# A change to a kernel

A Trainium2 kernel in raw Bass. Each change is traced through the code before it is run; then its result is given, and at the end why.

## The inputs

From the reference program:

~~~python
kernel_name = 'mk_adaln_d1_jaxref_r4_f00bca'
_drawn_inputs = setup_inputs
def setup_inputs(seed: int=0):
    np.random.seed(seed)
    _w = jnp.asarray
    def _L0_attn_setup():
        import jax, jax.numpy as jnp
        import numpy as np
        EPS = 1e-08
        def _combine(c1, c2):
            a1, b1 = c1
            a2, b2 = c2
            return (a1 * a2, a2 * b1 + b2)
        key = jax.random.key(seed)
        ks = jax.random.split(key, 5)
        B, S, D = (4, 512, 256)
        H = 2 * D
        x = jax.random.normal(ks[0], (B, S, D), dtype=jnp.float32)
        rms_scale = jnp.ones((D,), dtype=jnp.float32)
        split_scale = jax.random.uniform(ks[1], (D,), dtype=jnp.float32)
        W_K = jax.random.normal(ks[2], (D, H), dtype=jnp.float32) * D ** (-0.5)
        W_ugg = jax.random.normal(ks[3], (D, 3 * H), dtype=jnp.float32) * D ** (-0.5)
        W_out = jax.random.normal(ks[4], (H, D), dtype=jnp.float32) * H ** (-0.5)
        return {'x': x, 'rms_scale': rms_scale, 'split_scale': split_scale, 'W_K': W_K, 'W_ugg': W_ugg, 'W_out': W_out}
    _L0_attn_in = _L0_attn_setup()
    def _L0_ffn_setup():
        import jax, jax.numpy as jnp
        import numpy as np
        N_EMBED = 256
        FFN_HIDDEN = 1024
        NUM_EXPERTS = 8
        TOP_K = 2
        key = jax.random.key(seed)
        ks = jax.random.split(key, 8)
        d, f, E = (N_EMBED, FFN_HIDDEN, NUM_EXPERTS)
        s_d = 1.0 / np.sqrt(d)
        s_f = 1.0 / np.sqrt(f)
        return {'x': jax.random.normal(ks[0], (2, 512, d), dtype=jnp.float32), 'Wg': jax.random.uniform(ks[1], (d, E), jnp.float32, -s_d, s_d), 'bg': jax.random.uniform(ks[2], (E,), jnp.float32, -s_d, s_d), 'W1': jax.random.uniform(ks[3], (E, d, f), jnp.float32, -s_d, s_d), 'b1': jax.random.uniform(ks[4], (E, f), jnp.float32, -s_d, s_d), 'W2': jax.random.uniform(ks[5], (E, f, d), jnp.float32, -s_f, s_f), 'b2': jax.random.uniform(ks[6], (E, d), jnp.float32, -s_f, s_f)}
    _L0_ffn_in = _L0_ffn_setup()
    _L0_c = _w((lambda *s: np.random.randn(*s).astype(np.float32) * 0.05)(4, 256))
    _L0_wmod = _w((lambda *s: np.random.randn(*s).astype(np.float32) * 0.05)(256, 6 * 256) * 256 ** (-0.5))
    _d = {'L0_attn_x': _L0_attn_in['x'], 'L0_attn_rms_scale': _L0_attn_in['rms_scale'], 'L0_attn_split_scale': _L0_attn_in['split_scale'], 'L0_attn_W_K': _L0_attn_in['W_K'], 'L0_attn_W_ugg': _L0_attn_in['W_ugg'], 'L0_attn_W_out': _L0_attn_in['W_out'], 'L0_ffn_Wg': _L0_ffn_in['Wg'], 'L0_ffn_bg': _L0_ffn_in['bg'], 'L0_ffn_W1': _L0_ffn_in['W1'], 'L0_ffn_b1': _L0_ffn_in['b1'], 'L0_ffn_W2': _L0_ffn_in['W2'], 'L0_ffn_b2': _L0_ffn_in['b2'], 'L0_c': _L0_c, 'L0_wmod': _L0_wmod}
    _x0 = _d['L0_attn_x']
    _d['L0_attn_x'] = jax.random.normal(jax.random.fold_in(jax.random.key(seed), 1), (4, 1024, 256), dtype=_x0.dtype)
    del _x0
    return _d
def setup_inputs(seed=0):
    import zlib
    import numpy as np
    out = dict(_drawn_inputs(seed))
    spreads = {'L0_attn_rms_scale': (1.0, 0.6)}
    factors = {'L0_attn_split_scale': 4.433,
     'L0_attn_W_K': 8.0,
     'L0_ffn_bg': 8.0,
     'L0_ffn_b1': 25.42,
     'L0_ffn_b2': 8.0}
    for name, (base, spread) in spreads.items():
        noise = np.random.default_rng([zlib.crc32(name.encode()), seed]).standard_normal(out[name].shape)
        drawn = base * np.exp(spread * noise) if base else spread * noise
        out[name] = jnp.asarray(drawn.astype(out[name].dtype))
    for name, factor in factors.items():
        out[name] = (out[name] * factor).astype(out[name].dtype)
    return out
~~~

## The kernel

This version passes the check below. Parts that the changes do not touch are left out, as marked.

~~~python
from contextlib import ExitStack
import concourse.bass as bass
from concourse import mybir
F32 = mybir.dt.float32
F32R = mybir.dt.float32r
BF16 = mybir.dt.bfloat16
I32 = mybir.dt.int32
ALU = mybir.AluOpType
ACT = mybir.ActivationFunctionType
AX = mybir.AxisListType.X
D = 256
H = 512
E = 8
# ... lines 14 to 16 left out
TE = 256
MW = 8
DW = D + MW
NG = 8
NB = 4
TOK = NG * T
CAP = TOK
MAGIC = 0x5F3759DF
NE0, NE = 5, 8
SPARE = E * CAP + E * 256
SENT = 16 * 8
KINDS = (("k_ready", 0), ("in_gated", 2), ("scanned", 1), ("o_gated", 3))
X_LOADED = ("x_loaded0", "x_loaded1", "x_loaded2")
SEMAPHORES = (
    "x_loaded0", "x_loaded1", "x_loaded2", "wk_loaded", "wugg_loaded", "wout_loaded", "wmod_loaded", "wmod2_loaded",
    "vec_loaded", "gate_loaded", "b2_loaded0", "b2_loaded1", "const_made", "iota_made", "vec_turned", "vec_copied", "c_sigmoid",
    "c_silu", "scale_made", "mod_made", "mod0_copied", "mod_copied", "mod_guarded", "mod_written", "mod_loaded0",
    "mod_loaded1", "mod_loaded2", "zero_made", "pads_zeroed", "w_high", "w_low", "wout_gated",
    "x_stats", "x_scaled", "h_ready", "h_squared", "rms_ready", "xn_ready", "xn_turned", "xn_high", "xn_low",
    "hx_ready", "main_done", "in_gated", "k_ready", "out_gated", "u_gated", "w_ready", "scanned",
    "o_gated", "projected", "x2_ready", "x2_stored0", "x2_stored1",
    "x2_summed", "x2_mean", "x2_squared", "x2_stats", "x2_scaled", "x2_scaled_last", "h2_ready", "h2_ready_last", "h2_turned", "h2t_copied", "logits_done",
# ... lines 39 to 45 stand in the diff
def build(nc, x, rms, split, W_K, W_ugg, W_out, Wg, bg, W1, b1, W2, b2, c, wmod, out):
    x_rows = x.rearrange("b s d -> (b s) d")
    out_rows = out.rearrange("b s d -> (b s) d")
    Xd = nc.dram_tensor("disp_x", (SPARE + 128, DW), F32, kind="Internal").ap()
    Xm = Xd.rearrange("r (q c) -> (r q) c", c=MW)
    modd = nc.dram_tensor("mod_rows", (NB, 6 * D), F32, kind="Internal").ap()
    def rows(t, g):
        return t[g * T:(g + 1) * T, :].rearrange("(j p) d -> p j d", p=128)
    with ExitStack() as ctx:
        def sb(stack, name, shape, dt=F32):
            return stack.enter_context(nc.sbuf_tensor(name, shape, dt))
        h2all = sb(ctx, "h2all", [128, 4 * NG, DW])
        wraw0 = sb(ctx, "wraw", [128, 4096])
        mb = sb(ctx, "mb", [128, 3, 6 * D])
        x2b = sb(ctx, "x2b", [128, 2, 4, D])
        ident = sb(ctx, "ident", [128, 128])
        upper = sb(ctx, "upper", [128, 128], BF16)
        ones = sb(ctx, "ones", [128, 128], BF16)
        zcol = sb(ctx, "zcol", [128, 1])
# ... lines 65 to 109 left out
        tp = [ctx.enter_context(nc.psum_tensor(f"tp{i}", [128, 512], F32)) for i in range(2)]
        mm = [ctx.enter_context(nc.psum_tensor(f"mm{i}", [128, 512], F32)) for i in range(4)]
# ... lines 112 to 117 left out
        nom = sb(ctx, "nom", [128, 2])
# ... lines 119 to 137 left out
        fh = sb(ctx, "fh", [128, 2, TE], F32R)
        fl = sb(ctx, "fl", [128, 2, TE], F32R)
        gbr = sb(ctx, "gbr", [128, 2, D])
        with ExitStack() as mixing:
            WH = sb(mixing, "WH", [128, 2, 2048], F32R)
            WL = sb(mixing, "WL", [128, 2, 2048], F32R)
            xh[1] = sb(mixing, "xh1", [128, 2, T], F32R)
            xl[1] = sb(mixing, "xl1", [128, 2, T], F32R)
            xb[1] = sb(mixing, "xb1", [128, 4, D])
            hb[2] = sb(mixing, "hb2", [128, 4, D])
            ob = sb(mixing, "ob", [128, T])
            og = sb(mixing, "og", [128, 2, T])
            sqk = sb(mixing, "sqk", [128, 4, D])
            wog[1] = sb(mixing, "wog1", [128, 4, D])
            hb[3] = sb(mixing, "hb3", [128, 4, D])
            kb = sb(mixing, "kb", [128, 4, T + 1])
            sgi = sb(mixing, "sgi", [128, 2, T])
            cy = sb(mixing, "cy", [128, 4])
        SH[1] = sb(ctx, "SH1", [128, 4096], F32R)
        SL[1] = sb(ctx, "SL1", [128, 4096], F32R)
        hl = sb(ctx, "hl", [128, NF, TE], F32R)
# ... lines 159 to 164 stand in the diff
        mtmp = x2f[0:NB, 6 * D:8 * D].rearrange("p (a d) -> p a d", a=2)
        h2f = h2all[:, :, :].rearrange("p a d -> p (a d)")
        wmod_sb = h2f[:, 0:12 * D].rearrange("p (c n) -> p c n", c=2)
        zfill = h2all[:, 31, :]
        wraw = [wraw0[:, :], h2f[:, 0:4096]]
        wat = wraw[0].rearrange("p (c n) -> p c n", c=2)
        em8 = iof[:, 0:32].rearrange("p (j e) -> p j e", j=4)
        ebase = iof[:, 32:64].rearrange("p (j e) -> p j e", j=4)
        thr = iof[:, 64:176].rearrange("p (e m) -> p e m", e=E)
        tq = iof[:, 176:178]
        nom0 = iof[:, 178:180]
        p32 = iof[:, 196:204].rearrange("p (h i) -> p h i", h=2)
        fills = iof[:, 204:207]
        rowsT = tp[0][:, :].rearrange("p (k t) -> p k t", k=2)
        dump = iof[:, 180:196].rearrange("p (j e) -> p j e", j=2)
        S = {name: ctx.enter_context(nc.semaphore("s_" + name)) for name in SEMAPHORES}
        own = {"dve_a": 0, "dve_b": 0, "dve_c": 0, "act_own": 0, "pool_own": 0}
        def past(e, name, n):
            if n > 0:
# ... lines 184 to 222 left out
        def split_high(e, n, q):
# ... lines 224 to 226 left out
            done = S["split_high1" if q < 4 else "split_high2"]
            if q < 4 and n >= 2:
                e.tensor_copy(SH[n % 2][:, r], wraw[n % 2][:, r]).then_inc(done, 1)
            else:
                e.activation(SH[n % 2][:, r], wraw[n % 2][:, r], ACT.Copy).then_inc(done, 1)
        def split_low(e, n, q):
            r = slice(q * 512, (q + 1) * 512)
            e.wait_ge(S["split_high1" if q < 4 else "split_high2"], 4 * n + q % 4 + 1)
            e.tensor_tensor(SL[n % 2][:, r], wraw[n % 2][:, r], SH[n % 2][:, r].bitcast(F32), ALU.subtract)\
                .then_inc(S["split_low1" if q < 4 else "split_low2"], 1)
        def split_done(e, n):
            e.wait_ge(S["split_low1"], 4 * (n + 1))
            e.wait_ge(S["split_low2"], 4 * (n + 1))
        def counts_of(e):
            rs = [e.alloc_register(f"counts{h}") for h in range(2)]
            for h in range(2):
                e.reg_load(rs[h], kpk[0:1, h:h + 1])
            return rs
        def count_of(e, rs, n):
            k, half = (e.alloc_register(f"{name}{n}") for name in ("tiles", "half"))
            e.reg_alu(half, rs[n // (E // 2)], 5 * (n % (E // 2)), ALU.logical_shift_right)
            e.reg_alu(k, half, 1, ALU.logical_shift_right)
            e.reg_alu(k, k, 15, ALU.bitwise_and)
            e.reg_alu(half, half, 1, ALU.bitwise_and)
# ... lines 251 to 260 stand in the diff
        def counter(e, engine, names):
            now = dict.fromkeys(names, 0)
            rl = {}
            def grow(name, by):
                if rl:
                    e.reg_add(rl[name], rl[name], by)
                else:
                    now[name] += by
            def due(name, by=0):
                if by:
                    grow(name, by)
                if rl:
                    e.wait_ge(S[name], rl[name])
                    if engine in ("pool", "sp"):
                        e.sem_inc(S["tick_" + engine], 1)
                elif now[name]:
                    e.wait_ge(S[name], now[name])
            def to_registers():
                for name in names:
                    r = e.alloc_register(f"{engine}_{name}")
                    e.reg_mov(r, now[name])
                    rl[name] = r
            return due, grow, to_registers
# ... lines 284 to 287 left out
        def sp_program(e):
            def load_w1(n):
                raw = wraw[n % 2]
                e.dma_start(raw[:, 0:2048].rearrange("p (c n) -> p c n", c=2),
                            W1[n].rearrange("(c p) n -> p c n", p=128)).then_inc(S[f"raw_loaded{n % 2}"], 16)
            def load_w2(n):
                raw = wraw[n % 2]
# ... lines 295 to 320 left out
            for n in range(E):
                e.dma_start(Xd[n * CAP:n * CAP + 128, :], zfill).then_inc(S["pads_zeroed"], 16)
# ... lines 323 to 328 left out
            load_w1(0)
# ... lines 330 to 333 left out
            for g in range(NG):
# ... lines 335 to 340 left out
                if g == NG - 1:
                    e.wait_ge(S["sent0"], 4 * SENT)
                    load_w1(1)
# ... lines 344 to 346 left out
            r_pos, r_at, r_last, r_end, r_spare = (e.alloc_register("sp_" + k) for k in ("pos", "at", "last", "end", "spare"))
            r_late = [e.alloc_register("sp_late0"), e.alloc_register("sp_late1")]
            due, grow, to_registers = counter(e, "sp", ("rows_turned", "meta_copied"))
            def rows_at(n):
                e.reg_alu(r_at, r_pos, r_last, ALU.min)
                e.reg_add(r_at, r_at, n * CAP)
                e.reg_add(r_pos, r_pos, 128)
                return Xd[bass.ds(e.snap(r_at, min_val=0, max_val=E * CAP - 128), 128), :]
            def early_rows():
                e.reg_alu(r_at, r_pos, r_last, ALU.min)
                e.reg_alu(r_at, r_at, r_spare, ALU.max)
                e.reg_add(r_pos, r_pos, 128)
                return Xd[bass.ds(e.snap(r_at, min_val=0, max_val=SPARE), 128), :]
            def load(n):
                for j in range(2):
                    e.dma_start(xin[:, j, :], rows_at(n)).then_inc(S["rows_loaded"], 16)
            def early_load():
                for j in range(2):
                    e.dma_start(xin[:, j, :], early_rows()).then_inc(S["rows_loaded"], 16)
            def bound(q):
                e.reg_load(r_end, boundi[0:1, q:q + 1])
                e.reg_add(r_last, r_end, -128)
                e.reg_alu(r_spare, r_last, 31, ALU.arith_shift_right)
                e.reg_alu(r_spare, r_spare, SPARE, ALU.bitwise_and)
            e.reg_mov(r_pos, 0)
            e.wait_ge(S["first_bound"], 1)
            bound(0)
            e.wait_ge(S["sent0"], 4 * SENT)
            e.wait_ge(S["sent4"], SENT)
            e.wait_ge(S["pads_sent0"], 32)
            e.wait_ge(S["main_done"], 16 * (NG - 1))
            early_load()
            store_x2(NG - 1)
            for i in range(1, NE):
                e.reg_alu(r_pos, r_pos, r_end, ALU.min)
                due("rows_turned", 1)
                due("meta_copied", 1)
                if i == 3:
                    e.wait_ge(S["second_bound"], 1)
                    e.wait_ge(S["sent5"], SENT)
                    bound(1)
                if i == NE0:
                    e.reg_mov(r_late[0], r_pos)
                    bound(2)
                    e.reg_add(r_end, r_end, CAP)
# ... lines 392 to 401 stand in the diff
                    e.wait_ge(S["x2_stored0"], 16 * (NG // 2))
                    e.wait_ge(S["x2_stored1"], 16 * (NG // 2))
                    e.dma_start(b2b[:, 1:E, :].rearrange("p e d -> p (e d)"),
                                b2[1:E, :].rearrange("e d -> (e d)").partition_broadcast(128)).then_inc(S["b2_loaded1"], 16)
            e.reg_alu(r_pos, r_pos, r_end, ALU.min)
            e.reg_add(r_late[1], r_pos, -CAP)
            e.reg_mov(r_pos, r_late[0])
            e.wait_ge(S["counts_ready"], 1)
            e.reg_load(r_last, nmint[0:1, 0:1])
            e.wait_ge(S["sent6"], 2 * SENT)
            e.wait_ge(S["counts_ready"], 2)
            ks = counts_of(e)
            to_registers()
            for n in range(E):
                if n == 1:
                    e.wait_ge(S["pads_done"], 1)
                if n:
                    e.reg_load(r_last, nmint[0:1, n:n + 1])
                    e.reg_mov(r_pos, r_late[1] if n == 1 else 0)
                def tile(first, parts):
# ... lines 422 to 434 stand in the diff
            for j in range(2):
                e.dma_start(xin[:, j, :], Xd[0:128, :]).then_inc(S["rows_loaded"], 16)
        def pool_program(e):
            e.memset(ident[:, :], 0.0).then_inc(S["const_made"], 1)
            e.memset(upper[:, :], 1.0).then_inc(S["const_made"], 1)
            e.memset(ones[:, :], 1.0).then_inc(S["const_made"], 1)
            e.memset(zcol[:, :], 0.0).then_inc(S["const_made"], 1)
            e.wait_ge(S["const_made"], 4)
            e.affine_select(out=ident[:, :], in_=ident[:, :], compare_op=ALU.not_equal, fill=1.0, base=0,
                            pattern=[[-1, 128]], channel_multiplier=1).then_inc(S["const_made"], 1)
            e.affine_select(out=upper[:, :], in_=upper[:, :], compare_op=ALU.is_gt, fill=0.0, base=0,
                            pattern=[[1, 128]], channel_multiplier=-1).then_inc(S["const_made"], 1)
            e.memset(csum[:, :], 0.0).then_inc(S["const_made"], 1)
            e.memset(zfill, 0.0).then_inc(S["zero_made"], 1)
            e.iota(ioi[:, 0:32].rearrange("p (j e) -> p j e", j=4), [[0, 4], [1, E]], base=-8,
                   channel_multiplier=0).then_inc(S["iota_made"], 1)
            e.iota(ioi[:, 32:64].rearrange("p (j e) -> p j e", j=4), [[0, 4], [CAP, E]], base=0,
                   channel_multiplier=0).then_inc(S["iota_made"], 1)
            e.iota(ioi[:, 64:176].rearrange("p (e m) -> p e m", e=E), [[0, E], [TE, 14]], base=2 * TE,
                   channel_multiplier=0).then_inc(S["iota_made"], 1)
            e.iota(ioi[:, 176:178], [[128, 2]], base=-127, channel_multiplier=1).then_inc(S["iota_made"], 1)
            e.iota(ioi[:, 180:196].rearrange("p (j e) -> p j e", j=2), [[128, 2], [256, E]], base=E * CAP,
                   channel_multiplier=1).then_inc(S["iota_made"], 1)
            for i in range(E // 2):
                e.memset(p32[:, :, i], float(32 ** i)).then_inc(S["iota_made"], 1)
            e.iota(ioi[:, 178:180], [[128, 2]], base=0, channel_multiplier=0).then_inc(S["iota_made"], 1)
            for i in range(3):
                e.memset(iof[:, 204 + i:205 + i], float((i + 1) * TE)).then_inc(S["iota_made"], 1)
            e.memset(bounds[:, 0:1], 0.0).then_inc(S["iota_made"], 1)
            e.memset(bounds[:, 6:7], float(CAP)).then_inc(S["iota_made"], 1)
# ... lines 465 to 520 left out
            def ln2_modulate_half(half):
                g = NG - 1
                b = g // 2
                e.wait_ge(S["x2_scaled_last"], half + 1)
                hv = h2all[:, 4 * g + 2 * half:4 * g + 2 * half + 2, 0:D]
                link(e, e.tensor_tensor(hv, hv, bc(mod(b, 4), 2), ALU.mult), "pool_own")
                e.tensor_tensor(hv, hv, bc(mod(b, 3), 2), ALU.add).then_inc(S["h2_ready_last"], 1)
            def send(g, half):
# ... lines 529 to 533 left out
                for j in range(4 * g + 2 * half, 4 * g + 2 * half + 2):
# ... lines 535 to 565 left out
            due, grow, to_registers = counter(e, "pool", ("y_ready", "meta_copied", "y_sent0", "y_sent1", "gb_loaded"))
# ... lines 567 to 581 left out
            def add_second():
                due("y_sent0", 16)
                add(1)
                grow("y_sent1", 16)
# ... lines 586 to 606 left out
            with e.If_ne(r_few, 0):
# ... lines 608 to 613 left out
            to_registers()
            for n in range(E):
                def tile(first, parts):
                    if first and n + 1 < E:
                        e.wait_ge(S["split_low1"], 4 * (n + 2))
                        e.wait_ge(S["split_low2"], 4 * (n + 1) + 1)
                        for q in range(5, 8):
                            split_low(e, n + 1, q)
                    add_first()
                    if parts == 2:
                        due("y_ready", 1)
                    gather()
                    if parts == 2:
                        add_second()
                    else:
                        grow("y_sent0", 16)
                if n:
                    tile(True, 2)
                more_tiles(e, ks, n, tile)
            due("gb_loaded", 32)
# ... lines 634 to 640 stand in the diff
                e.wait_ge(S["scale_made"], 1)
                e.activation(WH[:, k, cols], wat[:, k, cols], ACT.Copy, scale=sv[:, k:k + 1]).then_inc(S["w_high"], 1)
            def mod_rows(n):
                e.wait_ge(S["mod_made"], n + 3)
                e.activation(modr[:, n * 512:(n + 1) * 512], mm[n][0:NB, :], ACT.Copy).then_inc(S["mod_copied"], 1)
            def ln1_scale(g):
                e.wait_ge(S["x_stats"], g + 1)
                past(e, "x2_ready", g - 3)
                for j in range(4):
                    i = e.activation(hb[g % 4][:, j, :], xb[g % 3][:, j, :], ACT.Identity,
                                     scale=rsn[:, g % 2, 0, j:j + 1], bias=rsn[:, g % 2, 1, j:j + 1])
                i.then_inc(S["x_scaled"], 1)
            def ln1_square(g):
                e.wait_ge(S["h_ready"], g + 1)
                past(e, "rms_ready", g - 1)
                past(e, "h_squared", g)
                for j in range(4):
                    i = e.activation(sqj[:, j, :], hb[g % 4][:, j, :], ACT.Square, accum_out=ss[:, g % 2, j:j + 1])
                i.then_inc(S["h_squared"], 1)
            def ln1_xn(g):
                e.wait_ge(S["rms_ready"], g + 1)
                past(e, "xn_turned", 2 * g)
                for j in range(4):
                    i = e.activation(xnb[:, j, :], hb[g % 4][:, j, :], ACT.Copy, scale=rin[:, g % 2, j:j + 1])
                i.then_inc(S["xn_ready"], 1)
            def xn_high(g):
                for k in range(2):
                    e.wait_ge(S["xn_turned"], 2 * g + k + 1)
                    past(e, "main_done", 16 * (g - 1))
                    e.activation(xh[g % 2][:, k, :], tp[k][:, :], ACT.Copy).then_inc(S["xn_high"], 1)
            def gates_in(g, hc):
# ... lines 672 to 674 left out
                link(e, e.activation(kb[:, hc, 0:1], kb[:, hc, T:T + 1] if g % 2 else zcol[:, :], ACT.Copy), "act_own")
                e.wait_ge(S["main_done"], 4 * n + 1)
                e.activation(kb[:, hc, 1:T + 1], mm[0][:, :], ACT.Sigmoid).then_inc(S["k_ready"], 1)
                e.wait_ge(S["main_done"], 4 * n + 2)
                past(e, "u_gated", n - 1)
                e.activation(sgi[:, n % 2, :], mm[1][:, :], ACT.Sigmoid).then_inc(S["in_gated"], 1)
            def gate_out(g, hc):
                n = 4 * g + hc
                e.wait_ge(S["main_done"], 4 * n + 4)
                e.activation(mm[3][:, :], mm[3][:, :], ACT.Sigmoid).then_inc(S["out_gated"], 1)
# ... lines 685 to 699 left out
            def ln2_scale_half(half):
                g = NG - 1
                e.wait_ge(S["x2_stats"], NG)
                for j in range(2 * half, 2 * half + 2):
# ... lines 704 to 706 left out
                if half:
                    e.sem_inc(S["x2_scaled"], 1)
            def h2t_copy(g):
                past(e, "logits_done", g)
                for k in range(2):
                    e.wait_ge(S["h2_turned"], 2 * g + k + 1)
                    e.activation(h2T[:, k, :], tp[k][:, :], ACT.Copy).then_inc(S["h2t_copied"], 1)
            def h2t_copy_half(g, half):
                past(e, "logits_done", g)
                e.wait_ge(S["h2_turned"], 2 * g + half + 1)
                e.activation(h2T[:, :, half * 256:(half + 1) * 256], tp[1][:, :].rearrange("p (k t) -> p k t", k=2), ACT.Copy)\
                    .then_inc(S["h2t_copied"], 1)
            def gate_sigmoid(g):
                e.wait_ge(S["gate_diff"], g + 1)
                past(e, "weights_ready", g)
                if g < NG - 2:
                    e.activation(sgw[:, :, :], exw[:, :, :], ACT.Sigmoid).then_inc(S["gate_sigmoid"], 1)
                else:
                    e.activation(sgw[:, :, :], exw[:, :, :], ACT.Tanh, scale=0.5).then_inc(S["gate_sigmoid"], 1)
# ... lines 726 to 731 stand in the diff
            e.activation(vT[:, :], tp[0][:, 0:76], ACT.Copy).then_inc(S["vec_copied"], 1)
            e.wait_ge(S["vec_copied"], 1)
            e.activation(sgc[:, :], vT[:, 68:76], ACT.Sigmoid).then_inc(S["c_sigmoid"], 1)
            ln1_scale(0)
            weights_high(0, 0)
            weights_high(0, 1)
            mod_rows(0)
            ln1_square(0)
            weights_high(1, 0)
            weights_high(1, 1)
            ln1_xn(0)
            mod_rows(1)
            mod_rows(2)
            xn_high(0)
            for g in range(NG):
                gates_in(g, 0)
                if g >= 2:
                    h2t_copy(g - 2)
                gate_out(g, 0)
# ... lines 751 to 792 left out
            def gelu(n, f, parts):
                c_ = slice(0, 128 * parts)
                due("layer1_done", 1)
                due("layer2_done", 1)
                bias = vT[:, n * NF + f:n * NF + f + 1]
                e.activation(hh[:, f, c_], mm[f % 4][:, c_], ACT.Gelu_apprx_tanh, bias=bias)
                e.activation(mm[f % 4][:, c_], mm[f % 4][:, c_], ACT.Gelu_apprx_tanh, bias=bias)\
# ... lines 800 to 816 left out
                    if i == 1 and f == 2:
                        gate_sigmoid(g - 1)
                    if i == 1 and f == 6:
                        h2t_copy_half(g, 0)
                    if i == 2 and f == 0:
                        h2t_copy_half(g, 1)
                    if i == 3 and f == 0:
                        gate_sigmoid(g)
                    if i == 1 and f in (4, 5):
                        split_high(e, 1, f)
                    if i == 2 and f in (2, 4):
                        split_high(e, 1, 5 + f // 2)
                    if i == 2 and f == 6:
                        split_high(e, 1, 0)
                    if i == 3 and f in (2, 4, 6):
                        split_high(e, 1, f // 2)
                high_rows()
            e.wait_ge(S["counts_ready"], 2)
            ks = counts_of(e)
# ... lines 836 to 841 stand in the diff
                            split_high(e, n + 1, f)
                    high_rows()
                if n:
# ... lines 845 to 851 stand in the diff
                e.wait_ge(S["w_low"], 4)
                if n == 0:
                    e.wait_ge(S["mod_copied"], 3)
                    e.wait_ge(S["mod0_copied"], 2)
                for q in range(2 * part, 2 * part + 2):
                    emptied, kind = KINDS[q]
                    past(e, emptied, n)
                    c0 = kind * H + hc * 128
                    for k in range(2):
                        for t, (a, b) in enumerate(((WH, xh), (WH, xl), (WL, xh))):
                            i = e.matmul(mm[q][:, :], a[:, k, c0:c0 + 128], b[g % 2][:, k, :],
                                         start=(k == 0 and t == 0), stop=(k == 1 and t == 2))
                    i.then_inc(S["main_done"], 1)
            def main(g, hc):
                main_part(g, hc, 0)
                main_part(g, hc, 1)
            def turn_xn(g):
                e.wait_ge(S["xn_ready"], g + 1)
                e.wait_ge(S["vec_copied"], 1)
# ... lines 871 to 896 left out
            def turn_h2_half(g, half):
                if g == NG - 1:
                    e.wait_ge(S["h2_ready_last"], half + 1)
# ... lines 900 to 902 left out
                e.wait_ge(S["h2t_copied"], 2 * g + half)
                for k in range(2):
                    for j in range(2):
                        i = e.transpose(tp[1][:, k * 256 + j * 128:k * 256 + (j + 1) * 128],
                                        h2all[:, 4 * g + 2 * half + j, k * 128:(k + 1) * 128], ident[:, :])
# ... lines 908 to 928 left out
                if g in (NG - 3, NG - 2):
                    i = e.matmul(at_base(g), ones[:, :], csum[:, :], start=True, stop=True, skip_group_check=True)
                if g == NG - 1:
                    for j in range(4):
                        e.matmul(at_totals(), ones[:, :], selb[:, j, :], start=(j == 0), stop=False, skip_group_check=True)
                    i = e.matmul(at_totals(), ones[:, :], csum[:, :], start=False, stop=True, skip_group_check=True)
                i.then_inc(S["ranked"], 1)
            def turn():
                due("rows_loaded", 32)
                for k in range(2):
                    for j in range(2):
                        i = e.transpose(rowsT[:, k, j * 128:(j + 1) * 128], xin[:, j, k * 128:(k + 1) * 128], ident[:, :])
                i.then_inc(S["rows_turned"], 1)
            def layer1(n, f):
                w1h, w1l = (t[n % 2][:, 0:2048].rearrange("p (c n) -> p c n", c=2) for t in (SH, SL))
                if f >= 4:
                    due("hidden_low", 1)
                for k in range(2):
                    for t, (a, b) in enumerate(((w1h, fh), (w1h, fl), (w1l, fh))):
# ... lines 948 to 953 stand in the diff
                    due("hidden_low", 1)
                for j in range(parts):
                    for t, (a, b) in enumerate(((hh, w2h), (hh, w2l), (hl, w2h))):
                        i = e.matmul(yb[0][:, j * D:(j + 1) * D], a[:, f, j * 128:(j + 1) * 128], b[:, f, :],
                                     start=(f == 0 and j == 0 and t == 0), stop=(f == NF - 1 and t == 2),
                                     skip_group_check=True)
                i.then_inc(S["layer2_done"], 1)
            e.wait_ge(S["const_made"], 6)
            e.wait_ge(S["vec_loaded"], 64)
            e.transpose(tp[0][:, 0:76], vrow[:, :], ident[0:76, 0:76]).then_inc(S["vec_turned"], 1)
            e.wait_ge(S["c_silu"], 1)
            e.wait_ge(S["wmod_loaded"], 16)
            for to, c0 in ((mm[3], D), (yb[0], 0)):
                for k in range(2):
                    i = e.matmul(to[:, 0:D], scT[:, k, 0:1].to_broadcast([128, 128]), wmod_sb[:, k, c0:c0 + D],
                                 start=(k == 0), stop=(k == 1))
                i.then_inc(S["mod_made"], 1)
            for n in range(3):
                if n == 1:
                    e.wait_ge(S["wmod2_loaded"], 16)
                for k in range(2):
                    i = e.matmul(mm[n][0:NB, :], scT[:, k, :], wmod_sb[:, k, n * 512:(n + 1) * 512],
# ... lines 976 to 1005 left out
            e.sem_inc(S["layer2_done"], NF)
            e.wait_ge(S["split_low1"], 4)
            for i in range(NE):
                n = early(i)
                if i == NE0:
                    split_done(e, 1)
                due("rows_low", 1)
                for f in range(NF):
# ... lines 1014 to 1016 left out
                    layer1(n, f)
# ... lines 1018 to 1022 left out
                    if i == 0 and f == 4:
                        e.wait_ge(S["split_low2"], 4)
# ... lines 1025 to 1029 left out
                    if i == 2 and f == 0:
                        turn_h2_half(g, 1)
                    if i == 2 and f == 2:
                        logits(g)
                    if i == 3 and f == 0:
                        rank(g)
                    if f >= 4:
                        if f == 4 and i:
                            due("y_taken", 1)
                        layer2(n, f - 4, 2)
                layer2(n, NF - 4, 2)
                turn()
                for f in range(NF - 3, NF):
                    layer2(n, f, 2)
            e.wait_ge(S["counts_ready"], 2)
            ks = counts_of(e)
            to_registers()
            for n in range(E):
                if n:
# ... lines 1049 to 1057 stand in the diff
                            layer2(n, f - lag, parts)
                    layer2(n, NF - lag, parts)
                    turn()
                    for f in range(NF - lag + 1, NF):
                        layer2(n, f, parts)
                if n:
                    tile(True, 2)
                more_tiles(e, ks, n, tile)
        def dve_program(e):
            due, grow, to_registers = counter(e, "dve", ("gelu_done", "rows_high", "layer2_done", "y_taken", "y_sent0", "y_sent1",
                                                         "rows_loaded", "gb_loaded", "dve_d"))
            def rsqrt(v, y, a):
                yield from lk(e, e.tensor_scalar(a.bitcast(I32), v.bitcast(I32), 1, None, ALU.logical_shift_right), "dve_a")
                yield from lk(e, e.tensor_scalar(y.bitcast(I32), a.bitcast(I32), -1, MAGIC, ALU.mult, ALU.add), "dve_a")
                for _ in range(3):
                    yield from lk(e, e.tensor_tensor(a, y, y, ALU.mult), "dve_a")
                    yield from lk(e, e.scalar_tensor_tensor(a, a, -0.5, v, ALU.mult, ALU.mult), "dve_a")
                    yield from lk(e, e.scalar_tensor_tensor(y, a, 1.5, y, ALU.add, ALU.mult), "dve_a")
            def moments(src, q, y, free, free_n, ready):
# ... lines 1077 to 1123 left out
            def low_rows():
                due("rows_high", 1)
                e.tensor_tensor(fl[:, :, :], rowsT, fh[:, :, :].bitcast(F32), ALU.subtract).then_inc(S["rows_low"], 1)
            def columns():
                due("rows_loaded", 32)
                e.tensor_reduce(xm[:, :, :], xin[:, :, D:DW].unsqueeze(3), AX, ALU.max).then_inc(S["meta_copied"], 1)
            def recur(g, hc):
# ... lines 1131 to 1133 left out
                e.tensor_tensor(mm[2][:, :], mm[2][:, :], sgi[:, n % 2, :], ALU.mult).then_inc(S["u_gated"], 1)
                e.wait_ge(S["k_ready"], n + 1)
                e.wait_ge(S["u_gated"], n + 1)
                e.scalar_tensor_tensor(mm[2][:, :], kb[:, hc, 1:T + 1], 1.0, mm[2][:, :], ALU.subtract, ALU.mult)\
                    .then_inc(S["w_ready"], 1)
                e.wait_ge(S["w_ready"], n + 1)
                e.tensor_tensor_scan(ob[:, :], kb[:, hc, 0:T], mm[2][:, :], cy[:, hc:hc + 1] if g % 2 else 0.0,
# ... lines 1141 to 1144 left out
                e.tensor_tensor(og[:, n % 2, :], ob[:, :], mm[3][:, :], ALU.mult).then_inc(S["o_gated"], 1)
# ... lines 1146 to 1169 left out
            def top2(g):
# ... lines 1171 to 1175 left out
                def first(src, mx, to):
# ... lines 1177 to 1183 left out
                yield from first(Lg[:, :, :], m1, sel1)
                yield from lk(e, e.scalar_tensor_tensor(rt[:, 1, :, :], sel1, -3e38, Lg[:, :, :], ALU.mult, ALU.add), "dve_b")
                yield from lk(e, e.tensor_reduce(m2, rt[:, 1, :, :], AX, ALU.max), "dve_b")
                yield from first(rt[:, 1, :, :], m2, sel2)
# ... lines 1188 to 1209 left out
            def place(g):
# ... lines 1211 to 1228 left out
                if g == NG - 2:
# ... lines 1230 to 1233 left out
                    e.tensor_scalar(bounds[:, 7:10], fills, base[:, 1, 1:2], float(CAP), ALU.min, ALU.add)
# ... lines 1235 to 1248 left out
            def pads_go(n0, n1):
# ... lines 1250 to 1254 left out
                e.tensor_scalar(prei[:, :, n0:n1], t, float(DW // MW), float(D // MW), ALU.mult, ALU.add)\
# ... lines 1256 to 1276 left out
            def tile_counts():
                e.tensor_scalar(less[:, 0:1], bounds[:, 5:6], float(TE), None, ALU.subtract)
                yield
                yield from lk(e, e.tensor_scalar(less[:, 1:2], bounds[:, 9:10], float(CAP), None, ALU.subtract), "dve_a")
# ... lines 1281 to 1291 left out
            e.tensor_scalar(mb[:, 0, D:2 * D], mm[3][:, 0:D], 1.0, None, ALU.add).then_inc(S["mod0_copied"], 1)
# ... lines 1293 to 1341 left out
            def hidden(f, parts):
                w_ = slice(0, 128 * parts)
                due("gelu_done", 1)
                e.tensor_tensor(hl[:, f, w_], mm[f % 4][:, w_], hh[:, f, w_].bitcast(F32), ALU.subtract)\
                    .then_inc(S["hidden_low"], 1)
            def row_weights(f, end, following):
                if f in range(1, 6):
                    due("dve_d", 1)
                if f == 0:
                    mark(e.tensor_tensor(a, at, nom[:, :].unsqueeze(2).to_broadcast([128, 2, 2]), ALU.is_ge))
                if f == 1:
                    mark(e.scalar_tensor_tensor(b, at, end, a, ALU.is_lt, ALU.mult))
                if f == 2:
                    mark(e.tensor_tensor(c_, b, xm[:, :, 0:2], ALU.mult))
                if f == 3:
                    mark(e.tensor_reduce(wB[:, :], c_, AX, ALU.add))
                if f == 4:
                    mark(following())
                if f == 5:
                    mark(e.tensor_reduce(tokn[:, :], xm[:, :, 4].bitcast(I32).unsqueeze(2), AX, ALU.max))
            def result(b2row, parts, fresh):
                due("layer2_done", NF)
                e.tensor_tensor(ytmp[:, 0:parts, :], yb[0][:, 0:parts * D].rearrange("p (j d) -> p j d", j=parts),
                                bc(b2row, parts), ALU.add).then_inc(S["y_taken"], 1)
                due("y_taken", 1)
                for j in range(parts):
# ... lines 1368 to 1374 left out
            grow("layer2_done", NF)
            mark(e.tensor_tensor(nom[:, :], nom0, bounds[:, 0:1].to_broadcast([128, 2]), ALU.add))
# ... lines 1377 to 1382 left out
            for i in range(NE):
# ... lines 1384 to 1387 left out
                for f in range(NF):
                    hidden(f, 2)
                    row_weights(f, bounds[:, q:q + 1], lambda: e.tensor_tensor(
                        nom[:, :], nom0, bounds[:, following:following + 1].to_broadcast([128, 2]), ALU.add))
# ... lines 1392 to 1421 left out
                due("dve_d", 1)
                low_rows()
                due("gb_loaded", 32)
                columns()
                if i == 0:
                    weave(choice)
                    some(4, spread)
                if i == 2:
                    weave(second)
                result(b2b[:, 1, :] if early(i) else b2e[:, :], 2, i == 0)
            ks = counts_of(e)
            to_registers()
            for n in range(E):
                if n == 1:
                    mark(e.tensor_tensor(nom[:, :], nom0, bounds[:, 9:10].to_broadcast([128, 2]), ALU.add))
                    due("dve_d", 1)
                elif n:
                    mark(e.tensor_scalar(nom[:, :], nom0, float(n * CAP), None, ALU.add))
                    due("dve_d", 1)
# ... lines 1441 to 1447 stand in the diff
                            if f in range(1, 6):
                                split_low(e, n + 1, f - 1)
                    due("dve_d", 1)
                    low_rows()
                    due("gb_loaded", 32)
                    columns()
                    result(b2b[:, n, :] if n else b2e[:, :], parts, False)
                if n:
                    tile(True, 2)
                more_tiles(e, ks, n, tile)
        block = ctx.enter_context(nc.Block())
        @block.sync
        def _(e):
            sp_program(e)
        @block.gpsimd
        def _(e):
            pool_program(e)
        @block.scalar
        def _(e):
# ... lines 1467 to 1489 left out
~~~

## The check

Each version is built for the chip and then run in the instruction-level simulator with its race detector on. The run must end, and the outputs must be finite and agree with the reference within bounds. A version can fail by a data race, a semaphore race, a deadlock, NaN or inf, wrong values, a read of memory that it has not written, or a refusal by the build. The simulator fills memory that was never written with NaN and refuses most reads of bytes that still belong to an earlier tile.

## Change 1, to the kernel above

~~~diff
--- before.py
+++ after.py
@@ -39,7 +39,7 @@
     "chosen", "ranked", "ranks_read", "places_ready", "sent0", "sent4", "sent5", "sent6", "counted", "first_bound", "second_bound",
     "total_counted", "counts_ready", "gate_diff", "gate_sigmoid", "weights_ready", "pad_places", "pads_sent0",
     "pads_sent1", "few_ready", "pads_done", "meta_made", "meta_copied", "gb_loaded", "tick_pool", "tick_sp",
-    "raw_loaded0", "raw_loaded1", "split_high1", "split_high2", "split_low1", "split_low2", "rows_loaded",
+    "rows_raw", "raw_loaded0", "raw_loaded1", "split_high1", "split_high2", "split_low1", "split_low2", "rows_loaded",
     "rows_turned", "rows_high", "rows_low", "layer1_done", "gelu_done", "hidden_low", "layer2_done", "y_taken",
     "y_ready", "y_sent0", "y_sent1", "dve_a", "dve_b", "dve_c", "dve_d", "act_own", "pool_own",
 )
@@ -159,6 +159,7 @@
         hh = sb(ctx, "hh", [128, NF, TE], F32R)
         ysb = sb(ctx, "ysb", [128, 2, D])
         ytmp = sb(ctx, "ytmp", [128, 2, D])
+        fr = sb(ctx, "fr", [128, 2, 128])
         x2f = x2b[:, :, :, :].rearrange("p a j d -> p (a j d)")
         b2b = x2f.rearrange("p (e d) -> p e d", e=E)
         modr = x2f[0:NB, 0:6 * D]
@@ -251,10 +252,10 @@
             return e.snap(k, min_val=1, max_val=CAP // TE - 1), half
         def more_tiles(e, rs, n, tile):
             k, half = count_of(e, rs, n)
+            with e.If_ne(half, 0):
+                tile(False, 1)
             with e.Fori(0, k):
                 tile(False, 2)
-            with e.If_ne(half, 0):
-                tile(False, 1)
         def tiles(e, rs, n, tile):
             tile(True, 2)
             more_tiles(e, rs, n, tile)
@@ -392,10 +393,8 @@
                     e.reg_add(r_last, r_last, CAP)
                     e.reg_mov(r_pos, CAP)
                 early_load()
-                if i == 2:
+                if i == 3:
                     split_done(e, 0)
-                    load_w1(2)
-                if i == 3:
                     load_w2(2)
                 if i == 4:
                     e.wait_ge(S["x2_scaled"], NG)
@@ -422,13 +421,16 @@
                     due("rows_turned", 1)
                     due("meta_copied", 1)
                     load(n)
-                    if first and n + 2 < E:
-                        split_done(e, n)
-                        load_w1(n + 2)
+                    if parts == 1:
+                        e.reg_add(r_pos, r_pos, -128)
+                    if first and n + 1 < E:
+                        split_done(e, n - 1)
+                        load_w1(n + 1)
                 if n:
                     tile(True, 2)
                 more_tiles(e, ks, n, tile)
                 if n and n + 2 < E:
+                    split_done(e, n)
                     load_w2(n + 2)
             due("rows_turned", 1)
             due("meta_copied", 1)
@@ -634,7 +636,7 @@
             due("y_sent0")
             due("y_sent1")
         def act_program(e):
-            due, grow, to_registers = counter(e, "act", ("layer1_done", "layer2_done", "rows_turned"))
+            due, grow, to_registers = counter(e, "act", ("layer1_done", "layer2_done", "rows_turned", "rows_low"))
             def weights_high(part, k):
                 cols = kinds_of(part)
                 e.wait_ge(S[("wk_loaded", "wugg_loaded")[part]], 16)
@@ -726,6 +728,7 @@
             def high_rows():
                 due("rows_turned", 1)
                 e.activation(fh[:, :, :], rowsT, ACT.Copy).then_inc(S["rows_high"], 1)
+                grow("rows_low", 1)
             e.wait_ge(S["const_made"], 4)
             e.activation(gl[:, :], zcol[:, :], ACT.Sigmoid)
             e.wait_ge(S["vec_turned"], 1)
@@ -836,6 +839,9 @@
             to_registers()
             for n in range(E):
                 def tile(first, parts):
+                    if parts == 1:
+                        due("rows_low")
+                        e.activation(fr[:, :, :], rowsT[:, :, 0:128], ACT.Copy).then_inc(S["rows_raw"], 1)
                     for f in range(NF):
                         gelu(n, f, parts)
                         if first and n + 1 < E and f >= 4:
@@ -845,7 +851,7 @@
                     tile(True, 2)
                 more_tiles(e, ks, n, tile)
         def pe_program(e):
-            due, grow, to_registers = counter(e, "pe", ("hidden_low", "y_taken", "rows_loaded", "rows_low"))
+            due, grow, to_registers = counter(e, "pe", ("hidden_low", "y_taken", "rows_loaded", "rows_low", "rows_raw"))
             def main_part(g, hc, part):
                 n = 4 * g + hc
                 e.wait_ge(S["xn_low"], 2 * g + 2)
@@ -948,6 +954,13 @@
                         i = e.matmul(mm[f % 4][:, 0:TE], a[:, k, f * 128:(f + 1) * 128], b[:, k, :],
                                      start=(k == 0 and t == 0), stop=(k == 1 and t == 2))
                 i.then_inc(S["layer1_done"], 1)
+            def layer1_half(n, f):
+                w1 = wraw[n % 2][:, 0:2048].rearrange("p (c n) -> p c n", c=2)
+                if f >= 4:
+                    due("hidden_low", 1)
+                for k in range(2):
+                    i = e.matmul(mm[f % 4][:, 0:128], w1[:, k, f * 128:(f + 1) * 128], fr[:, k, :], start=(k == 0), stop=(k == 1))
+                i.then_inc(S["layer1_done"], 1)
             def layer2(n, f, parts):
                 w2h, w2l = (t[n % 2][:, 2048:4096].rearrange("p (c n) -> p c n", c=NF) for t in (SH, SL))
                 if f >= 4:
@@ -1049,9 +1062,14 @@
                     split_done(e, n)
                 def tile(first, parts):
                     due("rows_low", 1)
+                    if parts == 1:
+                        due("rows_raw", 1)
                     lag = 4 if parts == 2 else 6
                     for f in range(NF):
-                        layer1(n, f)
+                        if parts == 2:
+                            layer1(n, f)
+                        else:
+                            layer1_half(n, f)
                         if f == lag:
                             due("y_taken", 1)
                         if f >= lag:
@@ -1441,7 +1459,7 @@
                 def tile(first, parts):
                     for f in range(NF):
                         hidden(f, parts)
-                        row_weights(f, float((n + 1) * CAP), lambda: e.tensor_scalar(nom[:, :], nom[:, :], float(TE), None, ALU.add))
+                        row_weights(f, float((n + 1) * CAP), lambda: e.tensor_scalar(nom[:, :], nom[:, :], float(128 * parts), None, ALU.add))
                         if first and n + 1 < E:
                             if f < 4:
                                 split_high(e, n + 1, f)
~~~

### Trace

**1. The hunks.**
- a. New semaphore `rows_raw`.
- b. New SBUF tensor `fr` [128, 2, 128] fp32.
- c. `more_tiles` runs the half tile before the `Fori` loop, on all five engines.
- d. SP early phase: `load_w1(2)` removed; `split_done(e, 0)` moves to `i == 3`.
- e. SP main phase: `r_pos` steps back 128 after a half tile; the first tile of expert n waits for `split_done(e, n - 1)` and loads W1[n+1]; `split_done(e, n)` now precedes `load_w2(n + 2)`.
- f. ACT counts `rows_low` in `high_rows`.
- g. ACT copies `rowsT[:, :, 0:128]` (PSUM `tp[0]`) into `fr` in a half tile.
- h. PE: `layer1_half` reads `wraw[n % 2][:, 0:2048]` and `fr`, writes `mm[f % 4][:, 0:128]`, after `rows_raw`.
- i. DVE: `nom` advances by `128 * parts`.

**2. Space and operands (b, h).** `fr` adds 2·128·4 = 1024 bytes per partition; the total cannot be formed from the printed allocations. `layer1_half` has two fp32 SBUF operands and a 128-column fp32 PSUM output, inside one bank, with `start=(k == 0)`. `fr` is allocated after the `mixing` stack closes, so it may sit on earlier bytes. ACT writes all of it before `rows_raw` lets PE read.

**3. `rows_low` and `rows_raw` counts (f, g).** Do ACT's waits name the right tile? `high_rows` grows the count once per tile prepared, and DVE's `low_rows` increments `rows_low` once per tile prepared. With m tiles prepared, the half tile's `due("rows_low")` waits for m, the `low_rows` of its own rows. That keeps ACT's read of `tp[0]` after DVE's read of the same bank. The call of `high_rows` for the first tile is left out. The next PE write of `rowsT` is `turn()`, after `due("rows_raw", 1)` in the same tile. `rows_raw` grows once per half tile on both sides, since all engines read `half` from `kpk`. A later write of `fr` follows ACT's `gelu` waits on `layer1_done` for all f of the earlier half tile. The counts agree.

**4. Positions (c, e, i).** SP's `load(n)` advances `r_pos` by 256; a half tile consumes 128, so −128 gives a net 128. Take n = 3 with half = 1: the first tile loads 0 and 128, the half loads 256 and 384 and leaves `r_pos` = 384, and the loop loads 384 and 512. DVE's `nom` starts at n·CAP + (0, 128) and gains 256, then 128: 384, 512. SP and DVE agree on these offsets. Rows 384 onward in the half's second slot are loaded twice, but `result(..., parts)` uses `0:parts` only.

**5. What `wraw[n % 2]` holds during expert n's half tile.** W1 goes to columns 0:2048, and W2 is taken from 2048:4096 (the body of `load_w2` is left out). W1[n+2] is now loaded in SP's first tile of expert n+1. That tile begins with `due("rows_turned", 1)`, the turn of SP's previous load. PE's `turn()` inside its tile t turns the rows of tile t+1. So SP's step for tile s waits for the `turn()` in PE's tile s−2.

Could the first tile of n+1 start while PE is still in the half tile? `k` has `min_val=1`. With k = 1 the order is first, half, full, first(n+1), and SP waits for the turn inside the half tile. That transpose follows all eight `layer1_half` calls on PE, and the Trainium skill, "PSUM — Partial Sum Buffer", states that matmuls start and complete in program order. The overwrite of W1[n] is therefore ordered after its last raw read. For n = 0 the same count holds for `load_w1(2)` in the first tile of n = 1, into `wraw[0]`.

**6. Who loads each W1.** W1[0] and W1[1] are loaded in the mixing phase. n = 1 loads W1[2], up to n = 6 loading W1[7]; n = 7 loads none. W2[2] comes at `i == 3`, and W2[3..7] after n = 1..5. Every expert gets both halves, so `raw_loaded` totals are unchanged. The wait in `split_high` (lines 224 to 226) is left out.

**7. Is the later W1 load early enough for its consumers?** W[n+1] is split during the first tile F of expert n: on DVE (`split_high` for f < 4, W1 columns) and on ACT (f ≥ 4). SP issues `load_w1(n + 1)` in its step for F, which waits for the turn in PE's tile F−2 and for `split_done(e, n - 1)`. That split ran in the first tile of n−1 or, for experts 0 and 1, in the mixing phase and the early phase. Both conditions lie before F, so no cycle arises there.

`load_w2(n + 1)` is issued at the end of SP's expert n−1, after `split_done(e, n - 1)` and the last step of n−1, also before F. `split_done(e, n)` before `load_w2(n + 2)` needs W1[n] and W2[n] loaded, which SP issued earlier in its own program. It also needs DVE, ACT and Pool to reach the first tile of n−1, whose rows SP loaded long before. For n = 1: ACT's `split_high` of expert 1 ends at `i == 3`. These waits can all be met.

**8. Write after read on `wraw`.** `load_w1(n + 1)` overwrites columns that `split_high` and `split_low` of n−1 read. `split_done(e, n - 1)` waits for `split_low1` and `split_low2` ≥ 4n, and each `split_low` waited for its `split_high`. For n = 1 that is ≥ 4, expert 0's split. `load_w2(n + 2)` has its own `split_done(e, n)`, replacing the one that left the first tile. At `i == 3`, `split_done(e, 0)` still precedes `load_w2(2)`.

**9. PE's read of raw W1[n].** Is it ordered after the DMA? PE runs `split_done(e, n)` before expert n, and for n = 0 `wait_ge(S["split_low1"], 4)`. Those splits read the loaded bytes after the load wait, so the order is transitive. `wraw[1]` is `h2f[:, 0:4096]`; `load_w1(1)` waits for `sent0` first, and no printed line writes those columns afterwards apart from the loads.

**10. Narrower `mm` write.** `layer1_half` writes 128 columns; `gelu` and `hidden` with `parts` = 1 read `0:128`. The `hidden_low` wait at f ≥ 4 is kept, and `layer1_done` still gains one per f. `lag` = 6 and the `y_taken` wait sit inside `tile`, so they move with it.

**11. Half tile followed by a tile of the same expert.** Pool's half branch keeps `grow("y_sent0", 16)`, the same counters in a new position. `add_first`, `gather` and part of `result` are left out; their printed waits are register counts that advance per tile regardless of order. The plain fp32 product replaces the three-term split and computes the same layer.

**12. Weighing.** No printed line yields a certain fault. The riskiest new access is `layer1_half` reading `wraw[n % 2]` against `load_w1` of expert n+2. SP's `due("rows_turned", 1)` closes it, given at least one full tile after the half (`min_val=1`). Residual risks, in order: a race on that edge or on `tp[0]`, SBUF space for `fr`, and Pool's unprinted handling of the half tile. The version is expected to pass.

Verdict before the run: it passes the check (chance of passing: 66 in 100).

### Result

The version passed the check. It also gave the right result on a Trainium2 chip.

## Why change 1 passed

A near version failed with a data race:

~~~text
RaceCondition: Single-core race (core 0)
WRITE(wraw) without proper synchronization with prior op READ(wraw) which is Pool instruction #204, but this WRITE is only synchronized with Pool instructions through #145. The current op is SDMA packets on HWDGE queue of SP (qSPDynamicHW) engines 0,1,2,3,4,5,6,7,8,9,10,11,12,13,14,15 (#88 on engine 0).
Prior Instruction I-1883 :  PL TensorTensor wait:S[s_split_high2]>=10 out=[dt.float32r@SL0_set+2560:[[4096, 128], [1, 512]]] in=[dt.float32@wraw_set+2560:[[4096, 128], [1, 512]], dt.float32@SH0_set+2560:[[4096, 128], [1, 512]]] op=AluOpType.subtract  update:S[s_split_low2]++1
[cut]
~~~

From that version to this one:

~~~diff
--- before.py
+++ after.py
@@ -431,4 +431,5 @@
                 more_tiles(e, ks, n, tile)
                 if n and n + 2 < E:
+                    split_done(e, n)
                     load_w2(n + 2)
             due("rows_turned", 1)
~~~

The change turns the first tile's `split_done(e, n)` into `split_done(e, n - 1)`. In the earlier kernel that wait also protected `load_w2(n + 2)`, which overwrites the buffer of expert n. The added `split_done(e, n)` restores the protection.

The message names the read. Offset 2560 = 5·512 gives q = 5, and `split_high2>=10` = 4n + q % 4 + 1 gives n = 2. So I-1883 is Pool's `split_low(e, n + 1, q)` in the first tile of expert 1, reading `wraw[0]`.

The writer is an SP DMA into `wraw`: `load_w2(4)` at the end of SP's expert 2. The `dma_start` of `load_w2` is not printed, but `load_w1` writes only columns 0:2048, which do not hold offset 2560, and the later `load_w2(6)` follows `split_done(e, 3)`. Without the added line, SP's last such wait is `split_done(e, 1)`, `split_low2` ≥ 8. That Pool read makes increment 10, and the added line waits for 12.

`rows_turned` does not always cover the gap. SP's step for tile s waits for PE's turn in tile s−2. If expert 2 has only two tiles, that turn precedes PE's own `split_done(e, n)` for expert 2. That is likely the case here, though the counts are not printed.

The rule comes from the message: a DMA write must be ordered after earlier reads of the same bytes. The near version on a chip is not run.

The trace in hindsight. Step 8 decided it: it saw that `load_w2(n + 2)` needs its own `split_done(e, n)`. Step 12 ranked the `layer1_half` edge riskiest; step 5's s−2 count for that edge holds.

Step 7 is false in "That split ran in the first tile of n−1": expert n−1 is split in the first tile of n−2. Its sentence that `load_w2(n + 1)` is issued at the end of SP's expert n−1 is false for n = 1: `if n` skips expert 0, and `load_w2(2)` is issued at `i == 3`, as step 6 says. The conclusion survives.

Steps 3, 5, 6 and 11 rested on left-out lines (the first `high_rows`, `load_w2`'s columns, `split_high`'s load wait, Pool's `add_first` and `gather`). Step 7's "ends at `i == 3`" is printed only for ACT's `split_high`.

For the tested inputs, the pass settles the space for `fr`, the `tp[0]` order and Pool's half tile.

To carry over. When a change moves or weakens a wait placed before one load into a double-buffered staging tensor, list every later load into that tensor that relied on the same wait. Check each against the semaphore count of the last reader, using the smallest tile count an expert can have.
